# A change to a kernel

A Trainium2 kernel in raw Bass. Each change is traced through the code before it is run; then its result is given, and at the end why.

## The inputs

From the reference program:

~~~python
kernel_name = 'mk_gps_d1_gnn_r32_a1e355'
~~~

The reference program's inputs, by name, type and shape:

~~~text
x: float32 [3125, 256]
src: int32 [50000]
dst: int32 [50000]
edge_weight: float32 [50000]
L0_gnn_W: float32 [512, 256]
L0_gnn_b: float32 [256]
L0_mix_w_qkv: float32 [768, 256, 5]
L0_mix_bn_gamma: float32 [768]
L0_mix_bn_beta: float32 [768]
L0_mix_w_dw: float32 [768, 1, 5]
L0_mix_w_pw: float32 [768, 32, 1]
L0_mix_w_res: float32 [256, 512, 1]
L0_mix_b_res: float32 [256]
L0_ffn_Wr: float32 [256, 8]
L0_ffn_br: float32 [8]
L0_ffn_ln_g: float32 [8, 256]
L0_ffn_ln_b: float32 [8, 256]
L0_ffn_W1: float32 [8, 256, 1024]
L0_ffn_b1: float32 [8, 1024]
L0_ffn_W2: float32 [8, 1024, 256]
L0_ffn_b2: float32 [8, 256]
~~~

## The kernel

This version passes the check below. Parts that the changes do not touch are left out, as marked.

~~~python
from contextlib import ExitStack
import numpy as np
import concourse.bass as bass
from concourse import mybir
ALU = mybir.AluOpType
ACT = mybir.ActivationFunctionType
AX = mybir.AxisListType.X
F32 = mybir.dt.float32
BF16 = mybir.dt.bfloat16
F16 = mybir.dt.float16
I32 = mybir.dt.int32
ds = bass.ds
N, C, E = 3125, 256, 50000
T = 125
NT = N // T
EC = E // T
KC = 20
NK = EC // KC
GE = 8
GCOL = 3
NQ = GCOL * GE
NF = 6
# ... lines 23 to 26 left out
BQ = 112
ZA = 15
assert EB <= 4 * BQ
SPARE = 4 * BQ * EG
MID = float(KG * GE // 2)
Q3 = 768
OC = Q3 // 128
NG = 16
TC = 500
# ... lines 36 to 42 stand in the diff
SR = 8
YB = 5
AHEAD = 6
KL = KG - (GCOL - 1) * 128 + 2
GP = 2
G0 = GP * OC * 7
G1 = G0 + 18
GT = 32
SEG = NT + 3
# ... lines 52 to 56 left out
MAXNORM = float(np.float32(1.0 - 1e-5))
REACH = float(np.arctanh(np.float64(MAXNORM)))
# ... lines 59 to 65 left out
def over(eng, count, ring, body, ahead=0, peel=1):
    last = (count - ahead) // ring
    for t in range(min(peel * ring, count)):
        body(t, t % ring, t // ring)
    if last > peel:
        with eng.Fori(peel, last) as i:
            for s in range(ring):
                body(i * ring + s, s, i)
    for t in range(max(peel, last) * ring, count):
# ... lines 75 to 77 left out
def build(nc, io):
    with ExitStack() as ctx:
# ... lines 80 to 83 left out
        A = sb("arena_a", [128, OC * N])
        CC = sb("arena_c", [128, NT * C + 2 * N + GR * C])
        D = sb("arena_d", [128, 4 * H])
        ED = sb("arena_e", [128, 4 * H])
        X = sb("x", [128, NT, C])
# ... lines 89 to 96 left out
            def cut(n, dt=F32):
                a = area[:, at[0]:at[0] + n]
                at[0] += n
                return a if dt == F32 else a.bitcast(dt)
            return cut
        HC = A[:, :].rearrange("p (j n) -> p j n", j=OC)
        W1 = A[:, 0:NE * 2 * H].rearrange("p (e k h) -> p e k h", e=NE, k=2)
        b2s = A[0:3, NE * 2 * H:NE * 2 * H + NE * C // 2].bitcast(BF16).rearrange("p (e c) -> p e c", e=NE)
        ACC = CC[0:T, 2 * N:2 * N + NT * C].rearrange("p (t c) -> p t c", t=NT)
        S = CC[:, 0:2 * N]
        HT = S.rearrange("p (k n) -> p k n", k=2)
        R = CC[:, NT * C + 2 * N:]
        ring = R.rearrange("p (g c) -> p g c", g=GR)
        W2 = CC[:, 0:NE * 8 * C].rearrange("p (e k c) -> p e k c", e=NE, k=8)
        cut = cutter(small)
        iota, ident, tri, ones = [cut(128) for _ in range(4)]
        pcol = cut(1)
        jcol = cut(4)
        bg = cut(C)
        Wr = cut(2 * NE).rearrange("p (k e) -> p k e", k=2)
        br = cut(NE)
# ... lines 118 to 123 left out
        ones3 = cut(64, BF16)
        (rstd, s1, nrm, sq_h, sq_s, cc_, epsc, zbias, o2, f2, tmpa, tmpb, tmpc, rz, wgt1, wgt2, scl, hbias, rs1,
         root) = [cut(NT)[0:T, :] for _ in range(20)]
        stats = cut(NT * 6)[0:T, :].rearrange("p (t k) -> p t k", t=NT)
        mean_, var_ = [cut(NT)[0:T, :] for _ in range(2)]
        prod = A[0:T, 0:NT * EC // 2].bitcast(F16).rearrange("p (t c k) -> p t c k", t=NT, c=KC)
        cut = cutter(A[:, NT * EC // 2:])
# ... lines 131 to 135 left out
        cut = cutter(A)
        hotq = [cut(NQ * KC // 2, BF16)[0:T, :].rearrange("p (a q c) -> p a q c", q=NQ, c=4) for _ in range(2)]
        hotf = [cut(NF * NQ * KC // 2, BF16)[0:T, :].rearrange("p (a n c) -> p a n c", n=NF * NQ, c=4) for _ in range(2)]
        cut = cutter(A[:, 15000:])
# ... lines 140 to 142 left out
        cut = cutter(A[:, 15000:])
# ... lines 144 to 146 left out
        cut = cutter(ED)
# ... lines 148 to 154 left out
        cut = cutter(ED)
# ... lines 156 to 159 left out
        cut = cutter(ED)
        hot = [cut(T * 4, BF16).rearrange("p (n c) -> p n c", c=8) for _ in range(2)]
        cut = cutter(ED[:, 2656:])
        sel = [cut(T) for _ in range(SR)]
        sel_f = ED[:, 2656:2656 + 4 * BQ]
        cut = cutter(R)
# ... lines 166 to 172 left out
        cut = cutter(R[:, GR * C - 256:])
        ident_b, tri_b, ones_b = [cut(64, BF16) for _ in range(3)]
        ident_h = cut(64, F16)
        cut = cutter(R)
        pa, pb = [cut(EC)[0:T, :] for _ in range(2)]
        e_p = bn[0:T, 40:40 + EC // 2].bitcast(BF16)
        cut = cutter(D)
# ... lines 180 to 185 left out
        cut = cutter(D)
# ... lines 187 to 191 left out
        cut = cutter(D)
        oT = [cut(500).rearrange("p (k n) -> p k n", k=4) for _ in range(2)]
        osq = cut(512)[0:T, :]
        cut = cutter(bn)
# ... lines 196 to 198 left out
        cut = cutter(S)
        ab = [cut(2 * Q3)[0:T, :] for _ in range(2)]
        den = [cut(512)[0:T, :] for _ in range(2)]
        rden, vr = [cut(512)[0:T, :] for _ in range(2)]
        o = [cut(512)[0:T, :] for _ in range(2)]
        ksum = cut(NG)[0:T, :]
        b2f = ED[0:NE, 3660:3660 + C]
        cut = cutter(D)
# ... lines 207 to 214 stand in the diff
        xsb = [ED[:, 3040 + ZW * s:3040 + ZW * s + ZW] for s in range(4)]
        cut = cutter(A[:, NE * (2 * H + C // 2):])
        xeT = [cut(2 * 128).rearrange("p (k n) -> p k n", k=2) for _ in range(2)]
# ... lines 218 to 231 stand in the diff
        lcol, ocol = [cut(TB) for _ in range(2)]
        gates = sb("gates", [128, NE * NT])[0:T, :].rearrange("p (t e) -> p t e", t=NT)
        wcol = cut(4)
        pone, ppad = [cut(1) for _ in range(2)]
        expert_row = CC[:, NE * 8 * C:NE * 8 * C + TB].bitcast(I32)
        ps = ctx.enter_context(nc.psum_tensor("ps", [128, 8, 512], F32))
        psf = ps[:, :, :].rearrange("p b n -> p (b n)")
        def pair(b):
# ... lines 240 to 246 left out
        dve_step, pool_step = sem("dve_step"), sem("pool_step")
        row_in = sem("row_in")
        row_out = sem("row_out")
# ... lines 250 to 275 left out
        z_tr, z_T, z_lg = sem("z_tr"), sem("z_T"), sem("z_lg")
        routed, prefixed = sem("routed"), sem("prefixed")
        tok_slots = sem("token_slots_ready")
        zb_ready, z_put, z_put2, z_out, g_ready, g_out = sem("z_bias_ready"), sem("z_scaled"), sem("z_scaled_pool"), sem("z_stored"), sem("gates_ready"), sem("gates_stored")
        base_out = sem("out_base_stored")
        l_hot, l_own, l_tile, l_mm, l_idx = sem("list_hot"), sem("list_owner"), sem("list_tile"), sem("list_mm"), sem("list_indices")
# ... lines 282 to 289 left out
        def _(sp):
# ... lines 291 to 300 left out
            sp.dma_start(Wr, io["Wr"].rearrange("(k p) e -> p k e", p=128)).then_inc(ld_w, 16)
            sp.dma_start(br[0:T, :], io["br"].partition_broadcast(T)).then_inc(ld_w, 16)
# ... lines 303 to 334 left out
            for i, part in enumerate((bhi, bmid, blo)):
                sp.dma_start(b2s[i:i + 1, :, :], part).then_inc(b3_in, 16)
# ... lines 337 to 352 left out
            sp.wait_ge(g_ready, 1)
            sp.dma_start(z_t[0:112, :, C:ZW], gates[0:112, :, :]).then_inc(g_out, 16)
            sp.dma_start(z_t[112:T, :, C:ZW], gates[112:T, :, :]).then_inc(g_out, 16)
# ... lines 356 to 359 left out
        def _(pool):
            P = nc.gpsimd
            count = [0]
            def chain(ins):
                count[0] += 1
                ins.then_inc(pool_step, 1)
                pool.wait_ge(pool_step, count[0])
            P.iota(iota, [[1, 128]], base=0, channel_multiplier=0, allow_small_or_imprecise_dtypes=True).then_inc(pool_c, 1)
            P.iota(pcol, [[0, 1]], base=0, channel_multiplier=1, allow_small_or_imprecise_dtypes=True).then_inc(pool_c, 1)
            P.memset(zero, 0.0).then_inc(zeroed, 1)
            P.iota(jcol, [[1, 4]], base=0, channel_multiplier=4, allow_small_or_imprecise_dtypes=True).then_inc(pool_c, 1)
            P.iota(lval, [[128, GCOL]], base=0, channel_multiplier=1, allow_small_or_imprecise_dtypes=True).then_inc(pool_c, 1)
            P.iota(spare.rearrange("p k g -> p (k g)"), [[128, NK * GCOL]], base=SPARE, channel_multiplier=1,
                   allow_small_or_imprecise_dtypes=True).then_inc(pool_c, 1)
            P.iota(iota_c, [[1, 128], [0, KC]], base=0, channel_multiplier=0, allow_small_or_imprecise_dtypes=True).then_inc(pool_c, 1)
            P.iota(iota_g, [[1, T], [0, 8]], base=0, channel_multiplier=0, allow_small_or_imprecise_dtypes=True).then_inc(pool_c, 1)
# ... lines 376 to 382 left out
            P.tensor_tensor(field[:, 5, :], w_e, field[:, 4, :], ALU.subtract).then_inc(e_field, 1)
# ... lines 384 to 390 left out
            for g in range(GCOL):
                P.tensor_scalar(gcmp[:, :, g, :], gfirst_k, lval[:, g:g + 1], None, ALU.is_le)
                last = P.tensor_scalar(over_[:, :, g], ktot, lval[:, g:g + 1], None, ALU.is_le)
# ... lines 394 to 404 left out
            P.tensor_tensor(gcmp, gcmp, koff_k.unsqueeze(2).to_broadcast([128, NK, GCOL, NT]), ALU.mult).then_inc(e_offs, 1)
# ... lines 406 to 444 left out
            pool.wait_ge(added, 16 * TB)
        @block.tensor
        def _(pe):
            pe.wait_ge(e_mem, 1)
            for c in range(KC):
                mm = nc.tensor.matmul(ps[0:T, 0, 0:NT * NK], ident_b[0:T, 0:T], member[:, :, c, :], start=(c == 0), stop=(c == KC - 1))
            mm.then_inc(e_cnt, 1)
# ... lines 452 to 458 left out
            for u in range(5):
                pe.wait_ge(e_prod, u + 1)
                for t in range(5 * u, 5 * u + 5):
                    mm = nc.tensor.matmul(ps[0:T, 3, 0:EC], ident_h[0:T, 0:T], prod[:, t, :, :].rearrange("p c k -> p (c k)"),
                                          start=False, stop=(t == NT - 1))
            mm.then_inc(e_slot, 1)
            pe.wait_ge(ld_g, 48)
            def turn(t):
                pe.wait_ge(hb_ready, t + 1)
                need(pe, tp_evac, t - 1)
                for k in range(2):
                    mm = nc.tensor.transpose(ps[:, 4 - 2 * (t % 2), 128 * k:128 * k + T],
                                             hb[t % 2][:, 128 * k:128 * k + 128], ident[0:T, 0:T])
                mm.then_inc(tp_done, 1)
            def nodes(t):
# ... lines 474 to 476 left out
                for k in range(2):
                    mm = nc.tensor.matmul(ps[0:T, 5 + t % 3, :], HT[:, k, T * t:T * t + T], gnn2[:, k, :], start=(k == 0), stop=(k == 1))
                mm.then_inc(y_mm, 1)
# ... lines 480 to 486 left out
            for k in range(NK):
                pe.wait_ge(e_hot, k + 1)
                need(pe, e_stage, k - 1)
                for c in range(KC):
                    mm = nc.tensor.matmul(ps[:, k % 2, 0:NF * NQ], hotp[k % 2][:, :, c], hotf[k % 2][:, c // 4, :, c % 4],
                                          start=(c == 0), stop=(c == KC - 1))
                mm.then_inc(e_mm, 1)
# ... lines 494 to 498 left out
            for f in range(NF):
                for q in range(4):
                    mm = nc.tensor.transpose(psb[:, f, 128 * q:128 * q + BQ], recs_raw[:, q, :, f], ident_b[0:BQ, 0:BQ])
            mm.then_inc(e_tr, 1)
# ... lines 503 to 512 left out
            def project(n):
                i, j = n // OC, n % OC
                w = min(TC, N - i * TC)
                need(pe, qk_act, n - OC + 1)
                for k in range(2):
                    mm = nc.tensor.matmul(ps[:, j, 0:w], wq[:, k, 128 * j:128 * j + 128], HT[:, k, i * TC:i * TC + w],
                                          start=(k == 0), stop=(k == 1))
                mm.then_inc(qk_mm, 1)
# ... lines 521 to 526 left out
            def channel_rows(t):
# ... lines 528 to 530 left out
                for j in range(OC):
                    mm = nc.tensor.transpose(psf[0:T, 128 * j:128 * j + 128], HC[:, j, T * t:T * t + T], ident)
                mm.then_inc(p_h, 1)
            def channel_sums(t):
                pe.wait_ge(bd_ready, 1)
                need(pe, a_s, t)
                for j in range(OC):
                    mm = nc.tensor.matmul(psf[0:T, 1024 + 128 * j:1152 + 128 * j], HC[:, j, T * t:T * t + T], bd[:, j, :],
                                          start=True, stop=True)
                mm.then_inc(p_s, 1)
            def mix_transpose(t):
                pe.wait_ge(v_at, 5 * (t + 1))
                need(pe, a_oT, t)
                for k in range(4):
                    mm = nc.tensor.transpose(ps[:, 4, 128 * k:128 * k + T], o[t % 2][:, 128 * k:128 * k + 128], ident[0:T, 0:T])
                mm.then_inc(p_tr, 1)
            def mix_out(t):
                pe.wait_ge(a_oT, t + 1)
                need(pe, a_out, t)
                for k in range(4):
                    mm = nc.tensor.matmul(ps[0:T, 5, 0:C], oT[t % 2][:, k, :], wres[:, k, :],
                                          start=(k == 0), stop=(k == 3))
                mm.then_inc(p_ft, 1)
# ... lines 554 to 575 left out
            def logits(t):
                pe.wait_ge(z_T, t + 1)
                for k in range(2):
                    mm = nc.tensor.matmul(ps[0:T, 7, NE * t:NE * t + NE], zT[t % 2][:, k, :], Wr[:, k, :], start=(k == 0), stop=(k == 1))
                mm.then_inc(z_lg, 1)
            def token_transposes(t):
                pe.wait_ge(n_x, t + 1)
                need(pe, z_T, t - 1)
                for k in range(2):
                    mm = nc.tensor.transpose(ps[:, t % 2, 128 * k:128 * k + T], X[0:T, t, 128 * k:128 * k + 128], ident[0:T, 0:T])
                mm.then_inc(z_tr, 1)
            for k in range(2):
                nc.tensor.matmul(ps[0:T, 7, NE * NT:NE * NT + NE], ones[:, 0:T], Wr[:, k, :], start=(k == 0), stop=(k == 1))
            token_transposes(0)
            for t in range(1, NT):
                token_transposes(t)
# ... lines 592 to 607 stand in the diff
            pe.wait_ge(tok_slots, 1)
            def ex_x(b, s, r):
                pe.wait_ge(xs_in[s], 16 * (r + 1))
                need(pe, m_xe, 2 * b)
                for k in range(2):
                    mm = nc.tensor.transpose(ps[:, 6, 128 * k:128 * k + 128], xsb[s][:, 128 * k:128 * k + 128], ident)
                mm.then_inc(m_xt, 1)
            def ex_1(b, s):
                need(pe, m_xe, 2 * (b + 1))
                need(pe, m_w1, b + 1)
                need(pe, m_ge, b - 1)
                for j in range(8):
                    for k in range(2):
                        mm = nc.tensor.matmul(psf[:, 1024 * s + 128 * j:1024 * s + 128 * j + 128],
                                              W1b[s][:, k, 128 * j:128 * j + 128], xeT[s][:, k, :],
                                              start=(k == 0), stop=(k == 1))
                mm.then_inc(m_g1, 1)
            def ex_2(b, s, e):
# ... lines 626 to 628 left out
                nc.tensor.matmul(out, ones3[0:3, :], b2s[:, ds(e, 1), :], start=True, stop=False)
                for k in range(8):
                    mm = nc.tensor.matmul(out, gel[s][:, 128 * k:128 * k + 128], W2[:, ds(e, 1), k, :], start=False, stop=(k == 7))
                mm.then_inc(m_g2, 1)
            def expert_of(b):
                return pe.value_load(expert_row[0:1, ds(b, 1)], min_val=0, max_val=NE - 1)
            ex_x(0, 0, 0)
            def experts(b, s, r):
                ex_1(b, s % 2)
                if not isinstance(b, int) or b + 1 < TB:
# ... lines 639 to 643 left out
            over(pe, TB, 4, experts, ahead=1)
            ex_2(TB - 1, (TB - 1) % 2, expert_of(TB - 1))
        @block.scalar
        def _(act):
# ... lines 648 to 651 left out
            nc.scalar.activation(nrm, tmpa, ACT.Sqrt).then_inc(row_out, 1)
            act.wait_ge(row_in, 2)
            nc.scalar.activation(tmpb, tmpa, ACT.Sqrt).then_inc(row_out, 1)
            act.wait_ge(row_in, 3)
            nc.scalar.activation(tmpc, tmpa, ACT.Ln).then_inc(row_out, 1)
            act.wait_ge(ln_ready, 1)
            act.wait_ge(filled, 16)
            def make_h(t):
                need(act, tp_done, t - 1)
                nc.scalar.activation(hb[t % 2], X[0:T, t, :], ACT.Identity, bias=hbias[:, t:t + 1],
                                     scale=scl[:, t:t + 1]).then_inc(hb_ready, 1)
            def turn_out(t):
                act.wait_ge(tp_done, t + 1)
                nc.scalar.activation(HT[:, :, T * t:T * t + T],
                                     ps[:, 4 - 2 * (t % 2), 0:256].rearrange("p (k n) -> p k n", k=2)[:, :, 0:T],
                                     ACT.Copy).then_inc(tp_evac, 1)
            def nodes_out(t):
                act.wait_ge(y_mm, t + 1)
                need(act, y_out[t % YB], 16 * (t // YB))
                nc.scalar.activation(ybuf[t % YB], ps[0:T, 5 + t % 3, C:2 * C], ACT.Copy, scale=rs1[:, t:t + 1]).then_inc(y_ready, 1)
                nc.scalar.activation(ACC[:, t, :], ps[0:T, 5 + t % 3, 0:C], ACT.Copy, scale=rs1[:, t:t + 1]).then_inc(acc_ready, 1)
# ... lines 673 to 678 left out
            def stage_out(k):
                act.wait_ge(e_mm, k + 1)
                nc.scalar.activation(stage[:, k, :, :].rearrange("p g (e f) -> p f (g e)", f=NF),
                                     ps[:, k % 2, 0:NF * NQ].rearrange("p (f q) -> p f q", f=NF), ACT.Copy).then_inc(e_stage, 1)
# ... lines 683 to 693 left out
            def select(b):
# ... lines 695 to 698 left out
                nc.scalar.activation(sel[b % SR], hot[b // 8 % 2][:, :, b % 8], ACT.Copy, scale=wcols[:, b:b + 1]).then_inc(selm, 1)
            def project_out(n):
                i, j = n // OC, n % OC
                w = min(TC, N - i * TC)
                act.wait_ge(qk_mm, n + 1)
                nc.scalar.activation(HC[:, j, i * TC:i * TC + w], ps[:, j, 0:w], ACT.Copy).then_inc(qk_act, 1)
# ... lines 705 to 712 left out
            nc.scalar.activation(bnt, bnt, ACT.Sqrt).then_inc(row_out, 1)
            act.wait_ge(bn_ready, 1)
            for j in range(OC):
                nc.scalar.activation(HC[:, j, :], HC[:, j, :], ACT.Relu, bias=bnb[:, j:j + 1],
                                     scale=bna[:, j:j + 1]).then_inc(hc_ready, 1)
                for b in range(G0 + 3 * j, G0 + 3 * j + 3):
                    select(b + AH)
            def rows_out(t):
# ... lines 721 to 723 left out
                nc.scalar.activation(ab[t % 2][:, 0:Q3], h, ACT.Copy)
                need(act, a_s, t)
                nc.scalar.activation(squares, h, ACT.Square, accum_out=sq_h[:, t:t + 1]).then_inc(a_h, 1)
            def sums_out(t):
# ... lines 728 to 732 left out
                nc.scalar.activation(v_out[:, :, 64:96], v_in[:, :, 64:96], ACT.Copy)
# ... lines 734 to 742 left out
            def mix_copy(t):
                act.wait_ge(p_tr, t + 1)
                need(act, p_ft, t - 1)
                nc.scalar.activation(oT[t % 2], ps[:, 4, :].rearrange("p (k n) -> p k n", k=4)[:, :, 0:T], ACT.Copy).then_inc(a_oT, 1)
                need(act, a_sq, t)
                nc.scalar.activation(osq, o[t % 2], ACT.Square, accum_out=o2[:, t:t + 1]).then_inc(a_sq, 1)
            def mix_store(t):
                act.wait_ge(p_ft, t + 1)
                nc.scalar.activation(HC[0:T, 0:4, T * t:T * t + C // 4],
                                     ps[0:T, 5, 0:C].rearrange("p (q c) -> p q c", q=4), ACT.Copy).then_inc(a_out, 1)
# ... lines 753 to 774 left out
            nc.scalar.activation(tmpa, o2, ACT.Sqrt).then_inc(row_out, 1)
# ... lines 776 to 783 left out
            nc.scalar.activation(tmpa, f2, ACT.Sqrt).then_inc(row_out, 1)
            act.wait_ge(row_in, 5)
            nc.scalar.activation(tmpb, tmpa, ACT.Tanh).then_inc(row_out, 1)
            for b in range(EB - GT + NT // 2 + AH, EB):
                select(b)
            out_t = io["out"][0:N, :].rearrange("(t p) c -> p t c", p=T)
            for t in range(NT):
                act.wait_ge(z_tr, t + 1)
                need(act, z_lg, t - 1)
                nc.scalar.activation(zT[t % 2], ps[:, t % 2, 0:256].rearrange("p (k n) -> p k n", k=2)[:, :, 0:T], ACT.Copy).then_inc(z_T, 1)
# ... lines 794 to 796 left out
                if t == 18:
                    act.wait_ge(row_in, 6)
                    nc.scalar.activation(tmpb, tmpa, ACT.Sqrt).then_inc(row_out, 1)
                if t == 20:
                    act.wait_ge(row_in, 7)
                    nc.scalar.activation(tmpb, tmpa, ACT.Sqrt).then_inc(row_out, 1)
            act.wait_ge(zb_ready, 1)
            act.wait_ge(base_out, 32 * (NT // 5))
            for t in range(ZA):
                nc.scalar.activation(X[0:T, t, :], X[0:T, t, :], ACT.Identity, bias=zbias[:, t:t + 1],
# ... lines 807 to 815 stand in the diff
                need(act, m_g2, b - 1)
                for j in range(8):
                    ins = nc.scalar.activation(gel[s % 2][:, 128 * j:128 * j + 128],
                                               psf[:, 1024 * (s % 2) + 128 * j:1024 * (s % 2) + 128 * j + 128], ACT.Gelu,
                                               bias=b1c[s % 2][:, j:j + 1])
                ins.then_inc(m_ge, 1)
                if not isinstance(b, int) or b >= 1:
                    y_copy(b - 1, (s + 3) % 4)
            def y_copy(b, s):
# ... lines 825 to 827 left out
                nc.scalar.activation(ysb[s % 2], ps[:, 4 + s % 2, 0:C], ACT.Copy, scale=wcol[:, s:s + 1]).then_inc(m_y, 1)
            over(act, TB, 4, gelu)
            y_copy(TB - 1, (TB - 1) % 4)
        @block.vector
        def _(v):
            V = nc.vector
            count = [0]
            def chain(ins):
                count[0] += 1
                ins.then_inc(dve_step, 1)
                v.wait_ge(dve_step, count[0])
            V.memset(ones, 1.0)
            V.memset(ones3, 1.0)
            V.memset(ones_b, 1.0)
            v.wait_ge(pool_c, 2)
            V.tensor_scalar(tri, iota, pcol, None, ALU.is_gt)
            V.tensor_scalar(tri_b, iota, pcol, None, ALU.is_gt)
            V.tensor_scalar(ident_b, iota, pcol, None, ALU.is_equal)
            V.tensor_scalar(ident_h, iota, pcol, None, ALU.is_equal)
            V.tensor_scalar(ident, iota, pcol, None, ALU.is_equal)
# ... lines 848 to 850 left out
            chain(V.tensor_scalar(tile_f, e1, ROUND, -ROUND, ALU.add, ALU.add))
            chain(V.tensor_copy(tile_c.rearrange("p (c k) -> p k c", c=KC), tile_f.rearrange("p (k c) -> p k c", k=NK)))
            for t in range(NT):
                hit = V.tensor_scalar(member[:, t, :, :].rearrange("p c k -> p (c k)"), tile_c, float(t), None, ALU.is_equal)
            hit.then_inc(e_mem, 1)
            V.memset(same[:, 0, 0:NK], 0.0)
            for d in range(1, KC):
                pair_ = V.tensor_tensor(same[:, d - 1, NK * d:EC], tile_c[:, NK * d:EC], tile_c[:, 0:EC - NK * d], ALU.is_equal)
            pair_.then_inc(e_pairs, 1)
            V.scalar_tensor_tensor(field[:, 2, :], tile_f, -float(T), src_f, ALU.mult, ALU.add).then_inc(e_field, 1)
# ... lines 861 to 868 left out
            def layer_aggr():
                chain(V.tensor_tensor(tmpa, stats[:, :, 2], stats[:, :, 5], ALU.add))
                V.tensor_tensor(mean_, stats[:, :, 1], stats[:, :, 4], ALU.add)
                chain(V.tensor_tensor(tmpb, stats[:, :, 1], stats[:, :, 4], ALU.subtract))
                chain(V.scalar_tensor_tensor(tmpb, tmpb, 0.25, tmpb, ALU.mult, ALU.mult))
                chain(V.tensor_scalar(mean_, mean_, 0.5, None, ALU.mult))
# ... lines 875 to 877 left out
            v.sem_inc(row_in, 1)
# ... lines 879 to 882 left out
            v.wait_ge(row_out, 1)
            chain(V.reciprocal(rstd, nrm))
            chain(V.tensor_tensor(tmpa, var_, rstd, ALU.mult))
            V.scalar_tensor_tensor(tmpa, tmpa, float(C), rstd, ALU.mult, ALU.mult).then_inc(row_in, 1)
            v.wait_ge(e_pre, 1)
            chain(V.tensor_scalar(ng, ps[:, 2, 0:NT * NK], 1.0 / GE, up(GE), ALU.mult, ALU.add))
            chain(V.tensor_scalar(ng, ng, ROUND, -ROUND, ALU.add, ALU.add))
            ng_kt = ng.rearrange("p (t k) -> p k t", t=NT)
            gcum_k, gfirst_k = gcum.rearrange(kt, k=NK), gfirst.rearrange(kt, k=NK)
            v.wait_ge(row_out, 2)
# ... lines 893 to 896 left out
            chain(V.reciprocal(cc_, cc_))
# ... lines 898 to 901 left out
            chain(V.tensor_tensor(gfirst, gcum, koff, ALU.subtract))
            chain(V.tensor_tensor(gfirst_k[:, 1:NK, :], gfirst_k[:, 1:NK, :],
                                  gcum_k[:, 0:NK - 1, NT - 1:NT].to_broadcast([128, NK - 1, NT]), ALU.subtract))
            ng_last = gcum_k[:, :, NT - 1]
            V.tensor_copy(ktot[:, 0:1], ng_last[:, 0:1])
            chain(V.tensor_tensor(ktot[:, 1:NK], ng_last[:, 1:NK], ng_last[:, 0:NK - 1], ALU.subtract))
            chain(V.tensor_scalar(koff.rearrange(tk, t=NT), gfirst.rearrange("p (k t) -> p t k", k=NK), float(GE), -MID,
                                  ALU.mult, ALU.add))
            chain(V.tensor_tensor(ebase, koff[0:T, :], ps[0:T, 1, 0:NT * NK], ALU.add))
            v.sem_inc(e_groups, 1)
            for u in range(5):
                V.tensor_tensor(prod[:, 5 * u:5 * u + 5, :, :], member[:, 5 * u:5 * u + 5, :, :],
                                ebase.rearrange(tk, t=NT)[:, 5 * u:5 * u + 5, :].unsqueeze(2).to_broadcast([T, 5, KC, NK]),
# ... lines 915 to 917 left out
            chain(V.tensor_tensor(gtile[:, 1:NT], tl[:, 1:NT], tl[:, 0:NT - 1], ALU.subtract))
            chain(V.tensor_scalar(nblk, gtile, 1.0 / EG, up(EG), ALU.mult, ALU.add))
            chain(V.tensor_scalar(nblk, nblk, ROUND, -ROUND, ALU.add, ALU.add))
            chain(V.tensor_tensor_scan(bcum, nblk, nblk, 0.0, ALU.add, ALU.max))
            chain(V.tensor_tensor(nblk, bcum, nblk, ALU.subtract))
            chain(V.tensor_tensor(gtile, tl, gtile, ALU.subtract))
            chain(V.scalar_tensor_tensor(nblk, nblk, float(EG), gtile, ALU.mult, ALU.subtract))
            v.sem_inc(e_small, 1)
# ... lines 926 to 929 left out
            chain(V.reciprocal(nrm, nrm))
            v.wait_ge(row_out, 3)
            chain(V.scalar_tensor_tensor(s1, tmpc, 0.5, nrm, ALU.mult, ALU.mult))
            chain(V.tensor_tensor(sq_s, sq_s, s1, ALU.subtract))
# ... lines 934 to 936 left out
            chain(V.tensor_tensor(scl, rstd, s1, ALU.mult))
            V.reciprocal(rs1, s1)
            V.scalar_tensor_tensor(hbias, mean_, -1.0, scl, ALU.mult, ALU.mult).then_inc(ln_ready, 1)
            def slots(lo, hi):
# ... lines 941 to 944 left out
                chain(V.tensor_scalar(pb[:, cols], pb[:, cols], ROUND, -ROUND, ALU.add, ALU.add))
                chain(V.tensor_scalar(pc[:, cols], pb[:, cols], 1.0 / 128, down(128), ALU.mult, ALU.add))
                chain(V.tensor_scalar(pc[:, cols], pc[:, cols], ROUND, -ROUND, ALU.add, ALU.add))
                V.scalar_tensor_tensor(e_p[:, cols], pc[:, cols], -128.0, pb[:, cols], ALU.mult, ALU.add)
                chain(V.scalar_tensor_tensor(pa[:, cols], pb[:, cols], -float(GE), pa[:, cols], ALU.mult, ALU.add))
                chain(V.scalar_tensor_tensor(e_q[:, cols], pc[:, cols], float(GE), pa[:, cols], ALU.mult, ALU.add))
# ... lines 951 to 965 left out
            for k in range(NK):
# ... lines 967 to 973 left out
                for a in range(KC // 4):
                    part = slice(KC * k + 4 * a, KC * k + 4 * a + 4)
                    last = V.tensor_tensor(hotf[h][:, a, :, :].rearrange("p (f q) c -> p f q c", f=NF),
                                           hotq[h][:, a, :, :].unsqueeze(1).to_broadcast([T, NF, NQ, 4]),
                                           field[:, :, part].unsqueeze(2).to_broadcast([T, NF, NQ, 4]), ALU.mult)
                last.then_inc(e_hot, 1)
# ... lines 980 to 990 left out
            V.tensor_tensor(ACC, ACC, bg[0:T, :].unsqueeze(1).to_broadcast([T, NT, C]), ALU.add).then_inc(acc_init, 1)
# ... lines 992 to 1002 left out
            v.sem_inc(e_rec, 3)
            def hots(n):
# ... lines 1005 to 1007 left out
                V.tensor_tensor(hot[n % 2], rowb[:, 8 * n:8 * n + 8].unsqueeze(1).to_broadcast([128, T, 8]), iota_g,
                                ALU.is_equal).then_inc(hot_ready, 1)
# ... lines 1010 to 1020 left out
            def add_sums(b):
# ... lines 1022 to 1025 left out
                part = ACC[:, ds(t, 1), :].rearrange("p a c -> p (a c)")
# ... lines 1027 to 1030 left out
                V.tensor_tensor(part, part, pair(b), ALU.add).then_inc(g_acc, 1)
# ... lines 1032 to 1034 left out
            def project_stats(n):
                i, j = n // OC, n % OC
                w = min(TC, N - i * TC)
# ... lines 1038 to 1056 left out
            v.wait_ge(row_out, 4)
            chain(V.reciprocal(bna, bnt))
            chain(V.tensor_tensor(bna, bna, gamma, ALU.mult))
            chain(V.tensor_tensor(bnb, bmv[:, :, 0], bna, ALU.mult))
            V.tensor_tensor(bnb, beta, bnb, ALU.subtract).then_inc(bn_ready, 1)
# ... lines 1062 to 1068 left out
            def key_sums(t):
                v.wait_ge(a_s, t + 1)
                need(v, v_at, 5 * t)
                V.tensor_reduce(ksum, grouped(ab[t % 2])[:, :, 32:64], AX, ALU.add).then_inc(v_at, 1)
            def inverses(t):
                v.wait_ge(a_den, t + 1)
                V.reciprocal(rden, den[t % 2]).then_inc(v_at, 1)
            def values(t):
# ... lines 1077 to 1081 left out
            def products(t):
# ... lines 1083 to 1085 left out
                V.tensor_tensor(grouped(o[t % 2]), grouped(rden), ksum.unsqueeze(2).to_broadcast([T, NG, 32]), ALU.mult).then_inc(v_at, 1)
            for s in range(SEG):
# ... lines 1088 to 1100 left out
                if live:
                    values(t)
# ... lines 1103 to 1110 left out
            chain(V.reciprocal(cc_, epsc))
            chain(V.tensor_scalar(cc_, cc_, ATT_EPS, None, ALU.mult))
            v.wait_ge(row_out, 5)
# ... lines 1114 to 1116 left out
            chain(V.reciprocal(tmpa, tmpa))
# ... lines 1118 to 1122 left out
            chain(V.tensor_tensor(b2f, b2f, bhi, ALU.subtract))
            chain(V.tensor_copy(bmid, b2f))
            chain(V.tensor_tensor(b2f, b2f, bmid, ALU.subtract))
# ... lines 1126 to 1133 left out
            v.wait_ge(row_out, 6)
            V.tensor_scalar(tmpa, tmpa, MIN_NORM, None, ALU.max).then_inc(row_in, 1)
            add_sums(done)
            v.wait_ge(row_out, 7)
            v.wait_ge(row_in, 5)
            chain(V.reciprocal(tmpa, tmpa))
# ... lines 1140 to 1149 left out
            v.sem_inc(mixed, 1)
# ... lines 1151 to 1153 left out
            def row_stats(t):
                v.wait_ge(n_x, t + 1)
                V.bn_stats(stats[:, t, :], X[0:T, t, :]).then_inc(n_v, 1)
            for t in range(NT):
                V.scalar_tensor_tensor(X[0:T, t, :], ACC[:, t, :], 0.0, X[0:T, t, :], ALU.max, ALU.add).then_inc(n_x, 1)
                if t >= 1:
                    row_stats(t - 1)
            row_stats(NT - 1)
# ... lines 1162 to 1167 stand in the diff
            chain(V.tensor_tensor(tmpa, tmpa, rstd, ALU.mult))
            V.tensor_scalar(tmpa, tmpa, LN_EPS, None, ALU.add).then_inc(row_in, 1)
            v.wait_ge(row_out, 9)
            chain(V.reciprocal(rz, tmpb))
# ... lines 1172 to 1252 stand in the diff
            V.tensor_scalar(fetch, lcol, -1.0, 0.0, ALU.add, ALU.max)
            V.scalar_tensor_tensor(home, lcol, -1.0, ocol, ALU.add, ALU.add).then_inc(l_idx, 1)
            def expert_in(b, s):
                h = s % 2
                e = v.value_load(expert_row[0:1, ds(b, 1)], min_val=0, max_val=NE - 1)
                need(v, m_g1, b - 1)
                need(v, m_ge, b - 1)
                need(v, m_xe, 2 * b)
                v.sem_inc(dve_go, 1)
# ... lines 1262 to 1274 left out
            def expert_v(b, s, r):
                if not isinstance(b, int) or b + 1 < TB:
                    expert_in(b + 1, (s + 1) % 4)
            over(v, TB, 4, expert_v, ahead=1)
INPUTS = ["x", "src", "dst", "edge_weight", "gnn_W", "gnn_b", "w_qT", "bn_gamma", "bn_beta", "w_dw", "w_pwT",
          "w_resT", "b_res", "Wr", "br", "ln_gT", "ln_bT", "W1", "b1T", "W2", "b2"]
def kernel(x, src, dst, edge_weight, L0_gnn_W, L0_gnn_b, L0_mix_w_qkv, L0_mix_bn_gamma, L0_mix_bn_beta,
# ... lines 1282 to 1287 left out
    values = [x, src, dst, edge_weight, L0_gnn_W, L0_gnn_b, np.asarray(L0_mix_w_qkv)[:, :, 2].T,
# ... lines 1289 to 1294 left out
    for name, value in zip(INPUTS, values):
# ... lines 1296 to 1298 left out
    io["out"] = nc.dram_tensor("out", (N + 128, C), F32, kind="ExternalOutput").ap()
    io["y_d"] = nc.dram_tensor("y_d", (N, C), F32, kind="Internal").ap()
    io["rec_d"] = nc.dram_tensor("rec_d", (SPARE + NK * GCOL * 128, GE * NF), BF16, kind="Internal").ap()
    io["z_d"] = nc.dram_tensor("z_d", (N, ZW), F32, kind="Internal").ap()
    build(nc, io)
    return run_bass_kernel_spmd(nc, [arrays], core_ids=[0]).results[0]["out"][0:N]
~~~

## The check

Each version is built for the chip and then run in the instruction-level simulator with its race detector on. The run must end, and the outputs must be finite and agree with the reference within bounds. A version can fail by a data race, a semaphore race, a deadlock, NaN or inf, wrong values, a read of memory that it has not written, or a refusal by the build. The simulator fills memory that was never written with NaN and refuses most reads of bytes that still belong to an earlier tile.

## Change 1, to the kernel above

~~~diff
--- before.py
+++ after.py
@@ -36,7 +36,8 @@
 NE, H = 8, 1024
 TB = (2 * N + NE * 127) // 128
 ZW = C + NE
-LC = 5
+LA = [0, 3, 6, 9, 12, 13]
+LN_ = 3
 ROUND = 12582912.0
 CEIL = 127.0 / 128 - 0.5 + 1.0 / 256
 FLOOR = -0.5 + 1.0 / 256
@@ -207,8 +208,12 @@
         bhi, bmid, blo = [cut(C // 2, BF16)[0:NE, :] for _ in range(3)]
         zT = [cut(2 * T).rearrange("p (k n) -> p k n", k=2) for _ in range(2)]
         cut = cutter(D)
-        lists = [cut(2 * LC * 64, BF16)[0:T, :].rearrange("p (i n) -> p i n", i=2 * LC) for _ in range(2)]
-        owner = [cut(3 * LC * TB, BF16)[0:T, :].rearrange("p (i f b) -> p i f b", i=2 * LC, f=3) for _ in range(2)]
+        lists = [cut(LN_ * 256, BF16)[0:T, :].rearrange("p (a n c) -> p a n c", a=LN_, c=4) for _ in range(2)]
+        owner = [cut(LN_ * 6 * TB, BF16)[0:T, :].rearrange("p (a f b c) -> p a f b c", a=LN_, f=3, c=4) for _ in range(2)]
+        iota_4 = cut(256, BF16)[0:T, :].rearrange("p (n c) -> p n c", c=4)
+        slot_p, slot_q, tile_b = [cut(2 * LA[-1], BF16)[0:T, :] for _ in range(3)]
+        late = cut(64, BF16)[0:T, 0:T]
+        emin = cut(NE)[0:T, :]
         cut = cutter(D)
         gel = [cut(H) for _ in range(2)]
         W1b = [a.rearrange("p (k h) -> p k h", k=2) for a in (D[:, 2 * H:4 * H], ED[:, 0:2 * H])]
@@ -218,14 +223,16 @@
         ysb = [cut(C) for _ in range(2)]
         cut = cutter(ED)
         lg, oh1, oh2, cand, t1, t2 = [cut(200)[0:T, :].rearrange("p (t e) -> p t e", t=NT) for _ in range(6)]
-        msum, tot, cs, pos = [cut(200)[0:T, :] for _ in range(4)]
+        cs, pos, logit0 = [cut(200)[0:T, :] for _ in range(3)]
         m1, m2, i1, i2, e21, den1 = [cut(NT)[0:T, :] for _ in range(6)]
         sl = cut(2 * NT)[0:T, :].rearrange("p (t c) -> p t c", t=NT)
         bexp, bend, adj8 = [cut(NE)[0:T, :] for _ in range(3)]
         bcmp = cut(TB * NE)[0:1, :].rearrange("p (b e) -> p b e", b=TB)
         brow = cut(TB)[0:1, :]
         slot_b = sl.rearrange("p t c -> p (t c)")
-        slot_p, slot_q = [cut(2 * NT)[0:T, :] for _ in range(2)]
+        slot_f = cut(2 * NT)[0:T, :]
+        wrap = cut(200)[0:T, :]
+        msum_b = cut(100, BF16)[0:T, :]
         assert NE * 2 * H + NE * C // 2 + 2 * 256 + 2 * C <= OC * N
         cut = cutter(bn)
         fetch, home = [cut(TB, I32) for _ in range(2)]
@@ -592,16 +599,17 @@
                 logits(t - 1)
             logits(NT - 1)
             pe.wait_ge(routed, 1)
-            nc.tensor.matmul(ps[0:T, 0, 0:200], tri[0:T, 0:T], msum, start=True, stop=True)
-            nc.tensor.matmul(ps[0:T, 1, 0:200], ones[0:T, 0:T], msum, start=True, stop=True).then_inc(prefixed, 1)
-            for g in range(NT // LC):
+            nc.tensor.matmul(ps[0:T, 1, 0:200], ones3[0:T, 0:T], msum_b, start=True, stop=True).then_inc(prefixed, 1)
+            nc.tensor.matmul(ps[0:T, 0, 0:200], late, msum_b, start=True, stop=True).then_inc(prefixed, 1)
+            for g in range(len(LA) - 1):
                 pe.wait_ge(l_hot, g + 1)
                 pe.wait_ge(l_own, g + 1)
                 pe.wait_ge(l_tile, g + 1)
-                for i in range(2 * LC):
-                    mm = nc.tensor.matmul(ps[:, 2, 0:2 * TB], lists[g % 2][:, i, :],
-                                          owner[g % 2][:, i, 1:3, :].rearrange("p f b -> p (f b)"),
-                                          start=(g == 0 and i == 0), stop=(g == NT // LC - 1 and i == 2 * LC - 1))
+                for i in range(4 * LA[g], min(4 * LA[g + 1], 2 * NT)):
+                    a = i // 4 - LA[g]
+                    mm = nc.tensor.matmul(ps[:, 2, 0:2 * TB], lists[g % 2][:, a, :, i % 4],
+                                          owner[g % 2][:, a, 1:3, :, i % 4].rearrange("p f b -> p (f b)"),
+                                          start=(i == 0), stop=(i == 2 * NT - 1))
                 mm.then_inc(l_mm, 1)
             pe.wait_ge(w1_in, 16 * NE)
             pe.wait_ge(b3_in, 48)
@@ -807,9 +815,10 @@
                                      scale=rz[:, t:t + 1]).then_inc(z_put, 1)
             act.wait_ge(row_in, 8)
             nc.scalar.activation(e21, e21, ACT.Exp).then_inc(row_out, 1)
-            for g in range(NT // LC):
+            for g in range(len(LA) - 1):
+                n = LA[g + 1] - LA[g]
                 act.wait_ge(l_hot, g + 1)
-                nc.scalar.activation(owner[g % 2][:, :, 1, :], owner[g % 2][:, :, 0, :], ACT.Copy, scale=pone[0:T, :]).then_inc(l_own, 1)
+                nc.scalar.activation(owner[g % 2][:, 0:n, 1, :, :], owner[g % 2][:, 0:n, 0, :, :], ACT.Copy, scale=pone[0:T, :]).then_inc(l_own, 1)
             def gelu(b, s, r):
                 need(act, m_g1, b + 1)
                 need(act, m_gb, 3 * (b + 1))
@@ -1162,6 +1171,17 @@
             v.wait_ge(n_v, NT)
             layer_aggr()
             V.tensor_scalar(tmpa, var_, LN_EPS, None, ALU.add).then_inc(row_in, 1)
+            V.tensor_scalar(late, iota[0:T, 0:T], pcol[0:T, :], None, ALU.is_le)
+            V.tensor_copy(iota_4, iota[0:T, :].unsqueeze(2).to_broadcast([T, 128, 4]))
+            V.memset(slot_p, 0.0)
+            V.memset(slot_q, 0.0)
+            V.memset(wrap, 1.0)
+            chain(V.memset(tile_b, 0.0))
+            V.memset(wrap.rearrange("p (e t) -> p e t", e=NE)[:, :, 0:1], 0.0)
+            V.tensor_copy(tile_b[:, 0:2 * NT].rearrange("p (t c) -> p t c", c=2), iota[0:T, 0:NT].unsqueeze(2).to_broadcast([T, NT, 2]))
+            V.tensor_scalar(emin, iota[0:T, 0:NE], -100.0, None, ALU.add)
+            V.tensor_scalar(pone, pcol, 1.0, None, ALU.add)
+            chain(V.tensor_scalar(ppad, pcol, float(N + 1), None, ALU.add))
             v.wait_ge(row_out, 8)
             chain(V.reciprocal(rstd, tmpb))
             chain(V.tensor_tensor(tmpa, var_, rstd, ALU.mult))
@@ -1172,81 +1192,85 @@
             chain(V.tensor_tensor(rz, rz, rstd, ALU.mult))
             V.scalar_tensor_tensor(zbias, mean_, -1.0, rz, ALU.mult, ALU.mult).then_inc(zb_ready, 1)
             lift = [T, NT, NE]
+            part = logit0.rearrange("p (t e) -> p t e", t=NT)
+            v.wait_ge(z_lg, 1)
+            chain(V.tensor_tensor(part, mean_.unsqueeze(2).to_broadcast(lift),
+                                  ps[0:T, 7, NE * NT:NE * NT + NE].unsqueeze(1).to_broadcast(lift), ALU.mult))
+            chain(V.tensor_tensor(part, part, rstd.unsqueeze(2).to_broadcast(lift), ALU.mult))
+            chain(V.tensor_tensor(part, br[0:T, :].unsqueeze(1).to_broadcast(lift), part, ALU.subtract))
             v.wait_ge(z_lg, NT)
-            chain(V.tensor_tensor(cand, mean_.unsqueeze(2).to_broadcast(lift),
-                                  ps[0:T, 7, NE * NT:NE * NT + NE].unsqueeze(1).to_broadcast(lift), ALU.mult))
-            chain(V.tensor_tensor(lg, ps[0:T, 7, 0:NT * NE].rearrange("p (t e) -> p t e", t=NT), cand, ALU.subtract))
-            chain(V.tensor_tensor(lg, lg, rstd.unsqueeze(2).to_broadcast(lift), ALU.mult))
-            chain(V.tensor_tensor(lg, lg, br[0:T, :].unsqueeze(1).to_broadcast(lift), ALU.add))
-            eidx = iota[0:T, 0:NE].unsqueeze(1).to_broadcast([T, NT, NE])
+            chain(V.tensor_tensor(lg, ps[0:T, 7, 0:NT * NE].rearrange("p (t e) -> p t e", t=NT), rstd.unsqueeze(2).to_broadcast(lift), ALU.mult))
+            chain(V.tensor_tensor(lg, lg, part, ALU.add))
+            eidx = iota[0:T, 0:NE].unsqueeze(1).to_broadcast(lift)
+            eneg = emin.unsqueeze(1).to_broadcast(lift)
             def best(values, m, idx, hot):
                 chain(V.tensor_reduce(m, values, AX, ALU.max))
-                chain(V.tensor_tensor(t1, values, m.unsqueeze(2).to_broadcast([T, NT, NE]), ALU.is_equal))
-                chain(V.tensor_scalar(t1, t1, -100.0, 100.0, ALU.mult, ALU.add))
-                chain(V.tensor_tensor(t1, t1, eidx, ALU.add))
+                chain(V.tensor_tensor(t1, values, m.unsqueeze(2).to_broadcast(lift), ALU.is_equal))
+                chain(V.scalar_tensor_tensor(t1, t1, -100.0, eidx, ALU.mult, ALU.add))
                 chain(V.tensor_reduce(idx, t1, AX, ALU.min))
-                chain(V.tensor_tensor(hot, eidx, idx.unsqueeze(2).to_broadcast([T, NT, NE]), ALU.is_equal))
+                chain(V.tensor_tensor(hot, eneg, idx.unsqueeze(2).to_broadcast(lift), ALU.is_equal))
             best(lg, m1, i1, oh1)
             chain(V.scalar_tensor_tensor(cand, oh1, -3e38, lg, ALU.mult, ALU.add))
             best(cand, m2, i2, oh2)
+            V.tensor_tensor(msum_b.rearrange("p (e t) -> p t e", e=NE), oh1, oh2, ALU.add).then_inc(routed, 1)
             V.tensor_tensor(e21, m2, m1, ALU.subtract).then_inc(row_in, 1)
-            V.tensor_tensor(msum.rearrange("p (e t) -> p t e", e=NE), oh1, oh2, ALU.add).then_inc(routed, 1)
+            cs3, pos3 = [a.rearrange("p (e t) -> p e t", e=NE) for a in (cs, pos)]
             v.wait_ge(prefixed, 1)
-            chain(V.tensor_copy(tot, ps[0:T, 1, 0:200]))
-            chain(V.tensor_tensor_scan(cs, tot, tot, 0.0, ALU.add, ALU.max))
-            last = cs.rearrange("p (e t) -> p e t", e=NE)[:, :, NT - 1]
-            chain(V.tensor_copy(bexp, last))
-            chain(V.tensor_tensor(bexp[:, 1:NE], last[:, 1:NE], last[:, 0:NE - 1], ALU.subtract))
-            chain(V.tensor_scalar(bexp, bexp, 1.0 / 128, CEIL, ALU.mult, ALU.add))
+            chain(V.tensor_tensor_scan(cs, wrap, ps[0:T, 1, 0:200], 0.0, ALU.mult, ALU.add))
+            chain(V.tensor_scalar(bexp, cs3[:, :, NT - 1], 1.0 / 128, CEIL, ALU.mult, ALU.add))
             chain(V.tensor_scalar(bexp, bexp, ROUND, -ROUND, ALU.add, ALU.add))
             chain(V.tensor_tensor_scan(bend, bexp, bexp, 0.0, ALU.add, ALU.max))
+            v.wait_ge(prefixed, 2)
+            V.tensor_tensor(pos, cs, ps[0:T, 0, 0:200], ALU.subtract)
             chain(V.tensor_tensor(adj8, bend, bexp, ALU.subtract))
-            chain(V.tensor_scalar(adj8, adj8, 128.0, None, ALU.mult))
-            chain(V.tensor_tensor(adj8[:, 1:NE], adj8[:, 1:NE], last[:, 0:NE - 1], ALU.subtract))
-            chain(V.tensor_tensor(pos, cs, tot, ALU.subtract))
-            chain(V.tensor_tensor(pos, pos, ps[0:T, 0, 0:200], ALU.add))
-            pos_te = pos.rearrange("p (e t) -> p t e", e=NE)
-            chain(V.tensor_tensor(cand, pos_te, adj8.unsqueeze(1).to_broadcast([T, NT, NE]), ALU.add))
+            chain(V.scalar_tensor_tensor(cand, adj8.unsqueeze(1).to_broadcast(lift), 128.0, pos.rearrange("p (e t) -> p t e", e=NE),
+                                         ALU.mult, ALU.add))
             V.tensor_tensor(t1, cand, oh1, ALU.mult)
             chain(V.tensor_tensor(t2, cand, oh2, ALU.mult))
             V.tensor_reduce(sl[:, :, 0], t1, AX, ALU.add)
             chain(V.tensor_reduce(sl[:, :, 1], t2, AX, ALU.add))
-            chain(V.tensor_scalar(slot_q, slot_b, 1.0 / 128, FLOOR, ALU.mult, ALU.add))
-            chain(V.tensor_scalar(slot_q, slot_q, ROUND, -ROUND, ALU.add, ALU.add))
-            chain(V.scalar_tensor_tensor(slot_p, slot_q, -128.0, slot_b, ALU.mult, ALU.add))
-            v.wait_ge(row_out, 10)
-            chain(V.tensor_scalar(den1, e21, 1.0, None, ALU.add))
-            chain(V.reciprocal(wgt1, den1))
-            chain(V.tensor_tensor(wgt2, wgt1, e21, ALU.mult))
-            V.tensor_tensor(t1, oh1, wgt1.unsqueeze(2).to_broadcast([T, NT, NE]), ALU.mult)
-            chain(V.tensor_tensor(t2, oh2, wgt2.unsqueeze(2).to_broadcast([T, NT, NE]), ALU.mult))
-            V.tensor_tensor(gates, t1, t2, ALU.add).then_inc(g_ready, 1)
-            V.tensor_scalar(pone, pcol, 1.0, None, ALU.add)
-            V.tensor_scalar(ppad, pcol, float(N + 1), None, ALU.add)
+            chain(V.tensor_scalar(slot_f, slot_b, 1.0 / 128, FLOOR, ALU.mult, ALU.add))
+            chain(V.tensor_scalar(slot_q[:, 0:2 * NT], slot_f, ROUND, -ROUND, ALU.add, ALU.add))
+            chain(V.scalar_tensor_tensor(slot_p[:, 0:2 * NT], slot_q[:, 0:2 * NT], -128.0, slot_b, ALU.mult, ALU.add))
+            def columns(a, g):
+                n = LA[g + 1] - LA[g]
+                return a[:, 4 * LA[g]:4 * LA[g + 1]].rearrange("p (a c) -> p a c", c=4).unsqueeze(2), n
             def slot_lists(g):
-                n, o = 2 * LC, 2 * LC * g
                 need(v, l_mm, g - 1)
-                V.tensor_tensor(lists[g % 2], slot_p[:, o:o + n].unsqueeze(2).to_broadcast([T, n, 128]),
-                                iota[0:T, :].unsqueeze(1).to_broadcast([T, n, 128]), ALU.is_equal)
-                own = owner[g % 2][:, :, 0, :]
-                V.tensor_tensor(own, slot_q[:, o:o + n].unsqueeze(2).to_broadcast([T, n, TB]),
-                                iota[0:T, 0:TB].unsqueeze(1).to_broadcast([T, n, TB]), ALU.is_equal).then_inc(l_hot, 1)
+                sp_, n = columns(slot_p, g)
+                V.tensor_tensor(lists[g % 2][:, 0:n, :, :], sp_.to_broadcast([T, n, 128, 4]),
+                                iota_4.unsqueeze(1).to_broadcast([T, n, 128, 4]), ALU.is_equal)
+                sq_, n = columns(slot_q, g)
+                V.tensor_tensor(owner[g % 2][:, 0:n, 0, :, :], sq_.to_broadcast([T, n, TB, 4]),
+                                iota_4[:, 0:TB, :].unsqueeze(1).to_broadcast([T, n, TB, 4]), ALU.is_equal).then_inc(l_hot, 1)
             def slot_tiles(g):
                 v.wait_ge(l_hot, g + 1)
-                V.tensor_tensor(owner[g % 2][:, :, 2, :].rearrange("p (t c) b -> p t c b", c=2),
-                                owner[g % 2][:, :, 0, :].rearrange("p (t c) b -> p t c b", c=2),
-                                iota[0:T, LC * g:LC * g + LC].unsqueeze(2).unsqueeze(3).to_broadcast([T, LC, 2, TB]),
+                tb_, n = columns(tile_b, g)
+                V.tensor_tensor(owner[g % 2][:, 0:n, 2, :, :], owner[g % 2][:, 0:n, 0, :, :], tb_.to_broadcast([T, n, TB, 4]),
                                 ALU.mult).then_inc(l_tile, 1)
+            def gate_columns():
+                v.wait_ge(row_out, 10)
+                chain(V.tensor_scalar(den1, e21, 1.0, None, ALU.add))
+                chain(V.reciprocal(wgt1, den1))
+                chain(V.tensor_tensor(wgt2, wgt1, e21, ALU.mult))
+                V.tensor_tensor(t1, oh1, wgt1.unsqueeze(2).to_broadcast(lift), ALU.mult)
+                chain(V.tensor_tensor(t2, oh2, wgt2.unsqueeze(2).to_broadcast(lift), ALU.mult))
+                V.tensor_tensor(gates, t1, t2, ALU.add).then_inc(g_ready, 1)
+            def block_experts():
+                chain(V.tensor_tensor(bcmp, iota[0:1, 0:TB].unsqueeze(2).to_broadcast([1, TB, NE]),
+                                      bend[0:1, :].unsqueeze(1).to_broadcast([1, TB, NE]), ALU.is_ge))
+                chain(V.tensor_reduce(brow, bcmp, AX, ALU.add))
+                chain(V.tensor_scalar(expert_row[0:1, :], brow, NE - 1.0, None, ALU.min))
+                v.sem_inc(tok_slots, 1)
             v.wait_ge(b3_in, 48)
-            for g in range(NT // LC):
+            for g in range(len(LA) - 1):
                 slot_lists(g)
                 slot_tiles(g)
-            chain(V.tensor_tensor(bcmp, iota[0:1, 0:TB].unsqueeze(2).to_broadcast([1, TB, NE]),
-                                  bend[0:1, :].unsqueeze(1).to_broadcast([1, TB, NE]), ALU.is_ge))
-            chain(V.tensor_reduce(brow, bcmp, AX, ALU.add))
-            chain(V.tensor_scalar(expert_row[0:1, :], brow, NE - 1.0, None, ALU.min))
-            v.sem_inc(tok_slots, 1)
-            v.wait_ge(l_mm, NT // LC)
+                if g == 0:
+                    gate_columns()
+                if g == 2:
+                    block_experts()
+            v.wait_ge(l_mm, len(LA) - 1)
             chain(V.tensor_copy(ocol, ps[:, 2, 0:TB]))
             chain(V.scalar_tensor_tensor(lcol, ps[:, 2, TB:2 * TB], float(T), ocol, ALU.mult, ALU.add))
             chain(V.tensor_scalar(ocol, ocol, 0.0, ppad, ALU.is_equal, ALU.mult))
~~~

### Trace

1. Hunks in order.
   - Constants: `LC` goes; `LA`, `LN_` arrive.
   - D cuts: `lists` and `owner` reshaped; `iota_4`, `slot_p`, `slot_q`, `tile_b`, `late`, `emin` added.
   - ED cuts: `msum`, `tot` go; `logit0`, `slot_f`, `wrap`, `msum_b` arrive.
   - PE: prefix matmuls in banks 1 and 0, two `prefixed` increments; list matmuls in bank 2 over `LA`.
   - ACT: `owner` field 1 per group, `l_own`.
   - DVE after `layer_aggr`: constants built early, `pone`/`ppad` moved up.
   - DVE routing: `logit0` after `z_lg` 1 (bank 7), new tie-break, segmented scan, `gate_columns` after g=0, `block_experts` after g=2, final `l_mm` wait.

2. Sizes. TB = 7266//128 = 56. In D, `lists` takes 2*768 = 1536 and `owner` 2*1008 = 2016, giving 3552. `iota_4` reaches 3808, the three slot vectors 3886, `late` 3950 and `emin` 3958, against 4096. 768 floats are 1536 bf16 = 3*128*4, and 1008 floats are 2016 = 3*3*56*4. In ED: 1200+600+150+50+24+448+56+50+200+100 = 2878. `xsb` starts at 3040 and `b2f` at 3660, so both are clear.

3. Do the early writes hit live bytes? `wrap` is ED 2578:2778 and `msum_b` is 2778:2878, over `sel[0]` and `sel[1]` (from 2656). They are written after `v.wait_ge(n_v, NT)`. `n_x` consumed the finished ACC, whose `add_sums` took the matmul results, so the sel reads are over. `iota_4` and `late` lie above `zT` (D 384:884) and above `oT`/`osq` (to 1512). The earlier D cuts of lines 180 to 191 are left out and cannot be judged.
   - `lists` covers `bhi` and `zT`. `v.wait_ge(b3_in, 48)` and `z_lg` at NT precede it.

4. Constants. `late` = (column <= row), so the matmul gives the sum over k >= m. `pos = cs - suffix` is then the count in earlier tiles plus rows below m, the exclusive rank. The old `tri` form gave the same after adding. `wrap` is one except at t=0 of each expert, and the scan computes wrap*state + total, so it restarts eight times. The second memset into `wrap` follows `chain(V.memset(tile_b, 0.0))`. `ones3` is filled by `V.memset(ones3, 1.0)` and is 128 bf16 wide. `msum_b` holds 0 or 1, exact in bf16.

5. Blocks: `bexp` comes from per-expert totals and `adj8` = bend - bexp. `cand` = 128*adj8 + pos needs no subtraction of earlier experts. The tie-break gives e-100 as the minimum and compares with `emin` = e-100. Both agree with the old result. `slot_q` <= 56 and `slot_p` <= 127 are exact in bf16.

6. Prefix banks. PE fills bank 1, increments, then fills bank 0. DVE scans bank 1 at `prefixed` 1 and reads bank 0 only after `v.wait_ge(prefixed, 2)`. These are different banks. Each instruction has one PSUM input.

7. List groups. g=0: columns 0..11, n=3, half 0. g=2: 24..35, half 0, where `need(v, l_mm, g - 1)` asks for one finished group, the previous owner of that half. g=4: LA 12..13, n=1, PE takes i = 48, 49; pad columns 50, 51 are zeroed and not multiplied. `i // 4 - LA[g]` is 0 there. The moving slice has f stride 224 and b stride 4*56 = 224/56 = 4.
   - Correction of that stride: b steps 4 and f steps 4*56 = 224, so (f b) merges into 112 columns at step 4. `start` is at i=0 and `stop` at i=49.
   - ACT writes field 1 after `l_hot`, DVE writes field 2 after its own `l_hot` wait, and PE waits for both.

8. Deadlock? `gate_columns` waits for `row_out` 10 after slot group 0. ACT's Exp needs `row_in` 8, given right after `routed`, and stands before ACT's owner loop. SP's b3 transfers stand before its `g_ready` wait, so moving `g_ready` behind `b3_in` closes no cycle. `tok_slots` rises earlier, but PE meets that wait only after its list loop, and `ex_x` still needs `xs_in`. `t1`, `t2` are reused after the chained slot reductions. Any other waiters on `tok_slots` are not printed.

9. Bank 7. Old: `v.wait_ge(z_lg, NT)` stood before any DVE read of its logits or of its 8 columns at 200:208. New: `v.wait_ge(z_lg, 1)`, then `V.tensor_tensor(part, ..., ps[0:T, 7, NE * NT:NE * NT + NE] ...)`. The 8 columns at 200:208 were written by the `ones` matmuls ahead of `logits(0)`, so the value itself is ready. What else is using the bank? `logits(t)` writes `ps[0:T, 7, NE * t:NE * t + NE]` for t up to 24, in the same bank and partitions.

10. Does any other wait order them? Row_out counts: four up to the bn Sqrt, 5, 6, 7 in the mix part, 8 at t == 18, 9 at t == 20. DVE has waited for `row_out` 9, so ACT has passed zT of t=20. ACT issues zT 21..24 only after that Sqrt, and `logits(21)`..`logits(24)` need `z_T` 22..25. Those four matmul pairs therefore fall after the event DVE waited for, and nothing ties them to DVE's read. DVE has only a reciprocal, a few [125,25] operations and `zbias` before the read, while four ACT copies and transposes remain. Overlap is probable, not remote.

11. The Trainium skill's PSUM page states that a TensorE write and a VectorE read of one bank × quadrant at once is a collision even on disjoint columns, and asks for guarding by bank. Here the read at columns 200:208 and writes at 168:200 share bank 7, all four quadrants. The later `v.wait_ge(z_lg, NT)` guards only the `lg` read.

12. Weighing. Arithmetic, sizes, list indices and semaphore order hold up on the printed lines. The one unordered pair is DVE's `logit0` read of bank 7 against PE's last logits. The values would be right if only bytes were compared, which leaves some room for a pass. The forecast is a PSUM bank conflict reported as a data race.

Verdict before the run: it fails with a data race (chance of passing: 33 in 100).

### Result

The version failed with a data race.

~~~text
PsumBankConflict: PSUM bank conflict (core 0): DVE READ(ps) and the earlier PE WRITE(ps) both use PSUM bank 7, partitions 0-31, and nothing orders them: the earlier instruction is PE instruction #1702 and engine DVE is only synchronized with PE instructions through #1696.
Prior Instruction I-6047 :  PE Matmult out=[dt.float32@ps_set+3744:[[4096, 125], [1, 8]]] in=[dt.float32@small_set+781:[[1680, 128], [1, 8]], dt.float32@arena_d_set+509:[[4096, 128], [1, 125]]] start_tensor_calc=False stop_tensor_calc=True tile_size=(128, 128) tile_position=(0, 0)  update:S[z_lg]++1
Current Instruction I-18304 : DVE TensorTensor wait:S[z_lg]>=1 out=[dt.float32@arena_e_set+1600:[[4096, 125], [1, 200]]] in=[dt.float32@small_set+1627:[[1680, 125], [1, 25], [0, 8]], dt.float32@ps_set+3784:[[4096, 125], [0, 25], [1, 8]]] op=AluOpType.mult  update:S[dve_step]++1
~~~

## Trying a fix

Steps 9 to 11 found it. The message names `logits(20)`: its write at 3744 is bank 7, columns 160:168, instruction #1702, beyond DVE's #1696; the `logit0` read at 3784 is columns 200:208. That read must wait for `z_lg` at `NT`.

~~~diff
--- before.py
+++ after.py
@@ -1194,10 +1194,9 @@
             lift = [T, NT, NE]
             part = logit0.rearrange("p (t e) -> p t e", t=NT)
-            v.wait_ge(z_lg, 1)
+            v.wait_ge(z_lg, NT)
             chain(V.tensor_tensor(part, mean_.unsqueeze(2).to_broadcast(lift),
                                   ps[0:T, 7, NE * NT:NE * NT + NE].unsqueeze(1).to_broadcast(lift), ALU.mult))
             chain(V.tensor_tensor(part, part, rstd.unsqueeze(2).to_broadcast(lift), ALU.mult))
             chain(V.tensor_tensor(part, br[0:T, :].unsqueeze(1).to_broadcast(lift), part, ALU.subtract))
-            v.wait_ge(z_lg, NT)
             chain(V.tensor_tensor(lg, ps[0:T, 7, 0:NT * NE].rearrange("p (t e) -> p t e", t=NT), rstd.unsqueeze(2).to_broadcast(lift), ALU.mult))
             chain(V.tensor_tensor(lg, lg, part, ALU.add))
~~~

`z_lg` reaches `NT` only after the last logits matmul, so every bank 7 write precedes both DVE reads. The later wait becomes redundant. PE's logits need no DVE event that comes after this point, so no cycle arises, and no count or space total changes. The prefix reads use separate banks with matching waits. What remains is a fault hidden behind this stop, in the reshaped lists or in left-out lines, which looks unlikely. Chance of passing: 88 in 100.

The patched version passed the check.

The run confirms that the DVE read of the eight sums, held back to `z_lg` at `NT`, passes the simulator's check; the patched version was not run on a chip. The patch cures the fault but gives up building `logit0` beside the last logits. "That read must wait" is false as a must: sums written to a bank that PE leaves alone during the logits would also serve.

## Why change 1 failed

The deciding rule is in the Trainium skill's PSUM page: a TensorE write and a VectorE read collide by bank and quadrant, disjoint columns included. Before the change, `v.wait_ge(z_lg, NT)` stood ahead of the first read of the sums and so covered every logits write. By that page a chip that overlaps the two raises `PSUM_COLLISION` and mostly returns wrong reads; not run here.

The trace in hindsight. Steps 9 to 11 decided it. Step 11's range "writes at 168:200" is too narrow: `logits(19)` and `logits(20)` are unordered too, so the open writes span 152:200. Step 10 carries the same gap by counting only "Those four matmul pairs"; six are open. The sizes 3958 and 2878, the list groups and the strides recount correctly, the strides as step 7's own correction gives them; its first "b stride 4*56 = 224/56 = 4" is false, since 4*56 is the f stride. The result settles that the checker objects to the bank, not the bytes. The patched version's pass settles, for the simulator only, step 3's left-out D cuts and any unprinted `tok_slots` waiters of step 8.

To carry over. When a change lowers a wait so that one PSUM result can be read early, list every access by another engine to that bank and quadrants, not only to those columns, and check that each is ordered before the read or after it, by the new wait or by another.
